# Two-stage mixture-of-experts feed-forward network with gathered experts and low-rank output

A Trainium2 kernel in raw Bass, and a series of changes to it. Each change is traced through the code, then its result is given.

`plan()` lists work items of kinds A, G, B, S, R and F, and every engine walks the same slots: the Tensor engine issues an item's first product in slot k and its second product `LAG` slots later. Operands are split into a rounded high part and a residual (`XH`/`XL`, `HH`/`HL`, `WBH`/`WBL`), and three matmuls add up the product in PSUM. The G items gather samples by expert through `index`; their results pass through `TMP` and are added by the Pool into rows of `AC`, which has spare rows for empty table entries. The B items' and later weights arrive by DMA in the two slots of `ST` and are split by the Vector and Pool engines, and several later buffers lie over the memory released by `actx.close()`. Counting semaphores such as `s_z`, `s_down`, `s_fin`, `s_acc`, `s_w_hi` and `s_w_lo` order the engines, with waits computed from the plan.

## The inputs

The reference program's inputs, by name, type and shape:

~~~text
x: float32 [32, 128, 128]
cond_1024: float32 [32, 128]
L0_cond_gate_w: float32 [384, 4]
L0_cond_gate_b: float32 [4]
L0_cond_time_w: float32 [128, 8]
L0_cond_time_b: float32 [8]
L0_cond_ew1: float32 [4, 128, 512]
L0_cond_eb1: float32 [4, 512]
L0_cond_ew2: float32 [4, 512, 128]
L0_cond_eb2: float32 [4, 128]
L0_cond_sw1: float32 [128, 512]
L0_cond_sb1: float32 [512]
L0_cond_sw2: float32 [512, 128]
L0_cond_sb2: float32 [128]
L0_ffn_w_router: float32 [128, 8]
L0_ffn_w_gating: float32 [128, 8]
L0_ffn_w_gate: float32 [8, 128, 512]
L0_ffn_w_up: float32 [8, 128, 512]
L0_ffn_w_down: float32 [8, 512, 128]
L1_cond_W_router: float32 [8, 256]
L1_cond_router_bias: float32 [8]
L1_cond_s_w1: float32 [2, 256, 128]
L1_cond_s_w3: float32 [2, 256, 128]
L1_cond_s_w2: float32 [2, 128, 256]
L1_cond_r_w1: float32 [8, 128, 128]
L1_cond_r_w2: float32 [8, 128, 128]
L1_ffn_U1: float32 [128, 32]
L1_ffn_V1: float32 [32, 512]
L1_ffn_b1: float32 [512]
L1_ffn_U2: float32 [512, 32]
L1_ffn_V2: float32 [32, 128]
L1_ffn_b2: float32 [128]
~~~

## The kernel

This version passes the check below. Parts that the changes do not touch are left out, as marked.

~~~python
from contextlib import ExitStack
import concourse.bass as bass
from concourse import mybir
ALU = mybir.AluOpType
ACT = mybir.ActivationFunctionType
F32 = mybir.dt.float32
F32R = mybir.dt.float32r
AX = mybir.AxisListType.X
P = 128
NB = 32
NT = NB * P
BLK = 512
NBLK = NT // BLK
SEG = (0, 42, 86, 128)
LATE = NBLK - 3
LAG = 5
NH = LAG + 1
NS = 4
NG = 3
NZ = 4
NO = 2
WARM = 2
SM = {}
# ... lines 24 to 30 left out
SMALL = _at
SOON = SM["m2"][1]
AW = 1024
BW = 1536
UP = 2048
DN = 1536
FW = 1184
BIG = 3e38
NGRP = 19
NPAIR = 4 * NGRP
FRONT = 6
UROW = 1024 + 4
DROW = 1024 + 1 + P
NR = 3
class Item:
    def __init__(self, kind, blk, ex, f, last):
        self.kind, self.blk, self.ex, self.f, self.last = kind, blk, ex, f, last
        self.cols = BLK
        self.inplace = kind in "AG" or (kind == "F" and blk >= LATE)
class Order:
    def __init__(self, sem):
        self.sem, self.at = sem, {}
    def add(self, key):
        self.at[key] = len(self.at) + 1
    def of(self, key):
        return self.sem, self.at[key]
def plan():
    items = []
    for blk in range(FRONT):
        items += [Item("A", blk, 0, f, f == 3) for f in range(4)]
    for g in range(NGRP):
        items += [Item("G", g, 0, f, f == 3) for f in range(4)]
    for blk in range(FRONT, NBLK):
        items += [Item("A", blk, 0, f, f == 3) for f in range(4)]
    for ex in range(8):
        for blk in range(NBLK):
            items += [Item("B", blk, ex, f, f == 3) for f in range(4)]
    def shared(blk):
        return [Item("S", blk, f // 2, f % 2, False) for f in range(4)]
    def routed(blk):
        return [Item("R", blk, e, 0, e == 7) for e in range(8)]
    def final(blk):
        return [Item("F", blk, 0, f, f == 3) for f in range(4)]
    for b in range(0, NBLK, 2):
        items += shared(b) + shared(b + 1)
        for f in (b - 2, b - 1):
            if 0 <= f < LATE:
                items += final(f)
        items += routed(b) + routed(b + 1)
    for b in range(LATE, NBLK):
        items += final(b)
    return items
def bc(ap, axis, shape):
    return ap.unsqueeze(axis).to_broadcast(shape)
def build(nc, x_d, small_d, pack_d, wa_d, wb_d, wc_d, wf_d, scr_d, wup_d, wdown_d, out_d):
    with ExitStack() as ctx:
        def sb(name, shape, dt=F32, c=None):
            return (c or ctx).enter_context(nc.sbuf_tensor(name, shape, dt))
        def sem(name):
            return ctx.enter_context(nc.semaphore(name))
        XT = sb("XT", [P, NBLK, BLK])
        XHL = sb("XHL", [P, NBLK, 2, BLK], F32R)
        XH, XL = XHL[:, :, 0, :], XHL[:, :, 1, :]
        XS = XHL[:, :, :, :].rearrange("p b a (s t) -> p (b a s t)", t=P).rearrange("p (s a t) -> p s a t", a=2, t=P)
# ... lines 95 to 97 left out
        ST = sb("ST", [P, 2, BW])
        CWB = sb("CWB", [P, 2, 4 * BLK])
        HH = sb("HH", [P, NH, BLK], F32R)
        HL = sb("HL", [P, NH, BLK], F32R)
        TMP = sb("TMP", [P, 2, BLK])
        CB = sb("CB", [P, 2, BLK])
        LR = sb("LR", [P, NB, 16])
        TP = sb("TP", [P, NB, 8])
# ... lines 106 to 109 left out
        WP = sb("WP", [P, NPAIR])
# ... lines 111 to 116 left out
        q4 = sb("q4", [P, 128])
        r0 = sb("r0", [P, 32])
        r1 = sb("r1", [P, 32])
        r2 = sb("r2", [P, 32])
        actx = ctx.enter_context(ExitStack())
        GX = sb("GX", [P, NR, 4, 2, P], F32R, actx)
        AC = sb("AC", [P, NB + 4, P], F32, actx)
        WAS = sb("WAS", [P, 2, 2, 512], F32R, actx)
        GWU = sb("GWU", [P, NR, UROW], F32R, actx)
        GWD = sb("GWD", [P, NR, DROW], F32R, actx)
        WM = sb("WM", [P, 2, BLK], F32, actx)
        actx.close()
        Hf = sb("Hf", [P, NS, BLK])
        FOLD = sb("FOLD", [P, 12, 32])
        WBH1 = sb("WBH1", [P, BW], F32R)
        WBL1 = sb("WBL1", [P, BW], F32R)
        WCH = sb("WCH", [P, UP], F32R)
        WCL = sb("WCL", [P, UP], F32R)
        V2H = sb("V2H", [P, P], F32R)
        Sg = sb("Sg", [P, NG, BLK])
        WD = sb("WD", [P, 12, 4, 32], F32R)
        V1H = sb("V1H", [P, BLK], F32R)
        V1L = sb("V1L", [P, BLK], F32R)
        U2S = sb("U2S", [P, 4, 4, 32], F32R)
        V2L = sb("V2L", [P, P], F32R)
        PH = sb("PH", [P, BLK], F32R)
        PS = sb("PS", [P, 2, BLK], F32R)
        QS = sb("QS", [P, BLK], F32R)
        ps = [ctx.enter_context(nc.psum_tensor(f"ps{i}", [P, BLK], F32)) for i in range(8)]
        WBH, WBL = [WBH0, WBH1], [WBL0, WBL1]
        zb, ob, ab = ps[0:NZ], ps[NZ:NZ + NO], ps[NZ + NO:8]
        def S(name):
            return sm[:, SM[name][0]:SM[name][1]]
        def col(name, i=0):
            a = SM[name][0] + i
            return sm[:, a:a + 1]
# ... lines 153 to 175 left out
        s_fold, s_wd = sem("s_fold"), sem("s_wd")
        s_x_hi, s_x_lo0, s_x_lo = sem("s_x_hi"), sem("s_x_lo0"), sem("s_x_lo")
        s_a_hi, s_a_lo = sem("s_a_hi"), sem("s_a_lo")
        s_b_hi, s_b_lo = sem("s_b_hi"), sem("s_b_lo")
        s_fin, s_acc = sem("s_fin"), sem("s_acc")
        s_ab, s_ph, s_ps = sem("s_ab"), sem("s_ph"), sem("s_ps")
        s_chain, s_gp, s_ein, s_exp, s_q4, s_tanh = [sem(n) for n in ("s_chain", "s_gp", "s_ein", "s_exp", "s_q4",
                                                                      "s_tanh")]
        s_seg, s_sel, s_pairs, s_index, s_wm = [sem(n) for n in ("s_seg", "s_sel", "s_pairs", "s_index", "s_wm")]
        items = plan()
        slots = len(items) + LAG + 20
        for k, it in enumerate(items):
            if it:
                it.k = k
# ... lines 190 to 193 left out
        def done(kind, blk, ex, f):
            return pos[kind, blk, ex, f].k + LAG
# ... lines 196 to 200 left out
        def when(times, after=0):
            return {t + after: b for b, t in enumerate(times)}
# ... lines 203 to 273 left out
        def hidden(it):
            if it.kind in "AGF":
                return s_act, it.n + 1
            return (s_gated, n_gated[it.n]) if it.kind == "R" else (s_prod, n_prod[it.n])
        def hidden_place(it):
            return zb[it.z[0] % NZ][:, :] if it.inplace else Hf[:, it.n % NS, :]
# ... lines 280 to 302 left out
        def o_free(u):
            return (s_fin, u + 1) if u < n_units_ab else (s_ps, u - n_units_ab + 1)
# ... lines 305 to 308 left out
        def acc_done(t):
            return s_acc, 4 * (t + 1) if t < NGRP else 3 * NGRP + t + 1
        def acc_a(b):
            return acc_done(NGRP - 1) if b < FRONT else (s_fin, pos["A", b, 0, 3].u + 1)
# ... lines 313 to 317 left out
        for k in range(slots):
# ... lines 319 to 370 left out
                w_lo.add(("B",) + split_wb[k])
            if k in split_wc:
                w_hi.add(("C",) + split_wc[k])
                w_lo.add(("C",) + split_wc[k])
            if k == split_v1:
                w_hi.add("v1")
                w_lo.add("v1")
            if k == split_v2:
                w_hi.add("v2")
                w_lo.add("v2")
        ab_user = {i: key for key, i in ab_of.items()}
        def ab_bank(key):
            return ab[ab_of[key] % 2]
        def ab_free(key):
            user = ab_user[ab_of[key] - 2]
            if user == "pick":
                user = "B", "turn", 1
            if user[:2] == ("A", "half"):
                user = "A", 4 * user[2] + 3
            return ab_done.of(user)
        def q_bank(b):
            if b == NBLK - 1:
                return ob[(pos["R", b, 7, 0].u + 1) % NO]
            return ab_bank(("Q", b))
        def pick_place(g):
            v = lambda a: a.rearrange("p (t e) -> p t e", e=8)
            if g:
                return [v(ab_bank("pick")[:, i * 128:i * 128 + 128]) for i in range(3)]
            return v(q2[:, 0:128]), v(q2[:, 128:256]), v(q3[:, 128:256])
        def ph_free(key):
            before = [k for k, v in ph.at.items() if v == ph.at[key] - 1]
            if not before:
                return None
            return (s_ps, before[0][1] + 1) if before[0][0] == "P" else ab_done.of(before[0])
# ... lines 405 to 410 left out
        st_count = {key: i + 1 for fills in st_fills for i, key in enumerate(fills)}
        for key in st_fills[1]:
            st_count[key] += 1
        def st_split(key):
            if key[0] == "B":
                return w_lo.of(("B", key[1], 2))
            return [w_lo.of(("C", 0, 512)), w_lo.of(("C", 1, 512)), small.of("fold"), w_lo.of("v2")][key[1]]
        last_a = pos["A", NBLK - 1, 0, 3].n + 1
        load_x = {pos["G", g - NR, 0, 3].k + 1: g for g in range(NR, NGRP)}
        load_d = {pos["G", g - NR, 0, 3].k + LAG + 1: g for g in range(NR, NGRP)}
        gate_slots = {}
        for b in range(NBLK):
            for ex in range(8):
                free = pos["R", b - 1, ex, 0].k if b else done("B", 4 * (ex // 4) + 3, 7, 3)
                gate_slots.setdefault(max(scr_slots["B", b // 4], free) + 1, []).append((b, ex))
        def gate_place(ex):
            return CWB[:, ex // 4, (ex % 4) * BLK:(ex % 4) * BLK + BLK]
        stage_a = [ST[:, 0, 0:AW], ST[:, 1, 0:AW], CWB[:, 0, 0:AW], CWB[:, 0, AW:2 * AW], CWB[:, 1, 0:AW]]
        def tokens(it, part):
            if it.kind == "G":
                return GX[:, it.blk % NR, :, part, :]
            return XS[:, 4 * it.blk:4 * it.blk + 4, part, :] if it.kind == "A" else XHL[:, it.blk, part, :]
# ... lines 433 to 449 left out
        def expert_weights(i, h):
            if i == 0:
                return WAS[:, h, 0, :], WAS[:, h, 1, :]
            w = (GWD if h else GWU)[:, (i - 1) % NR, :]
            return w[:, 0:512], w[:, 512:1024]
        def biases(g):
            return GWU[:, g % NR, 1024:UROW].bitcast(F32)
        def result_bias(g):
            return GWD[:, g % NR, 1024:1025].bitcast(F32)
        def result_mask(g):
            return GWD[:, g % NR, 1025:DROW].bitcast(F32)
        def block_sums(b):
            return AC[:, 4 * b:4 * b + 4, :].rearrange("p s t -> p (s t)")
        def low_weights(it):
            i = 2 * it.ex + it.f if it.kind == "S" else 4 + it.ex
            return (WD[:, i, :, :] if it.kind in "SR" else U2S[:, it.f, :, :]).rearrange("p r c -> p (r c)")
        def sync_program(e):
# ... lines 467 to 479 left out
            for k in range(slots):
# ... lines 481 to 531 left out
                if k in fill_b:
                    ex = fill_b[k]
                    slot = ex % 2
                    if ex > 1:
                        i = st_fills[slot].index(("B", ex))
                        e.wait_ge(*st_split(st_fills[slot][i - 1]))
                        if st_fills[slot][i - 1] == ("C", 3):
                            e.wait_ge(*small.of("fold"))
                    elif ex == 1:
                        e.wait_ge(s_wa_lo, 3)
                    else:
                        e.wait_ge(s_wa_lo, 1)
                        e.wait_ge(s_wa0_lo, 1)
                    e.dma_start(ST[:, slot, :], wb_d[ex]).then_inc(f_st[slot], 16)
                if k in turned_b:
                    g = turned_b[k]
                    e.wait_ge(*ab_done.of(("B", "turn", g)))
                    e.dma_start(scr_d[1, g], q3[:, 0:P]).then_inc(f_scr[1][g], 16)
                if k in fill_c:
# ... lines 551 to 554 left out
                    if i < 2:
                        e.dma_start(ST[:, slot, 0:1024], wc_d[:, i * 1024:i * 1024 + 1024]).then_inc(f_st[slot], 16)
                    elif i == 2:
                        e.dma_start(ST[:, slot, 0:DN], wc_d[:, UP:UP + DN]).then_inc(f_st[slot], 16)
                    else:
                        e.dma_start(ST[:, slot, 0:FW], wf_d).then_inc(f_st[slot], 16)
                if k in add_y:
                    b = add_y[k]
                    e.wait_ge(*ab_done.of(("y", b)))
                    e.dma_start(out_d[:, b * BLK:b * BLK + BLK], CB[:, b % 2, :]).then_inc(f_out[b], 16)
                if LAG <= k < len(items) + LAG and items[k - LAG]:
                    it = items[k - LAG]
# ... lines 567 to 573 left out
        def indices(engine, g, a, b, most):
            _, v = nc.values_load_multi_w_load_instructions(
                index[0:1, g, a:b], engines=(engine,), min_val=0, max_val=most,
                skip_runtime_bounds_check_because="the table counts 32 samples and 4 experts and is clamped")
            return v
        def sources(g):
            return indices(mybir.EngineType.SP, g, 0, 4, NB - 1) + indices(mybir.EngineType.SP, g, 4, 5, 3)
# ... lines 581 to 585 left out
        def load_up(e, g, v):
            e.dma_start(GWU[:, g % NR, :].bitcast(F32),
                        wup_d[bass.ds(v[4], 1)].rearrange("x p n -> (x p) n")).then_inc(f_gu[g % NR], 16)
        def load_down(e, g, v):
            e.dma_start(GWD[:, g % NR, :].bitcast(F32),
                        wdown_d[bass.ds(v[4], 1)].rearrange("x p n -> (x p) n")).then_inc(f_gd[g % NR], 16)
        def tensor_program(e):
            e.wait_ge(s_zero, 1)
            for i in range(WARM):
                mm = e.matmul(ps[NZ - 1][:, :], AC[:, 4 * FRONT, :], block_sums(FRONT), start=i == 0, stop=i == WARM - 1)
            mm.then_inc(s_warm, 1)
            for k in range(slots):
                if k == 10:
                    bk = ab_bank("gl")
                    e.wait_ge(s_seg, 1)
                    e.matmul(bk[0:NB, 4:12], sc[:, :], S("tw"), start=True, stop=True)
                    for i in range(3):
                        mm = e.matmul(bk[0:NB, 0:4], Gs[:, i, :], Wseg[:, i, :], start=i == 0, stop=i == 2)
                    mm.then_inc(s_small, 1)
                    e.wait_ge(f_sm2, 16)
                    e.wait_ge(s_gp, 1)
                    e.matmul(ab_bank("t")[:, 0:256], S("ones"), q0[:, 0:256], start=True, stop=True).then_inc(
                        s_small, 1)
                if k == 14:
# ... lines 610 to 612 left out
                    e.matmul(bk[0:NB, 260:264], S("ones")[0:NB, 0:NB], small4[0:NB, 3, :], start=True,
                             stop=True).then_inc(s_small, 1)
                if k == 17:
                    bk = ab_bank("t")
# ... lines 617 to 640 left out
                if k in route_b:
# ... lines 642 to 645 left out
                    for t in range(4):
                        mm = e.matmul(bk[:, t * 8:t * 8 + 8], XT[:, b, t * P:t * P + P], S("wrx"), start=True,
                                      stop=True)
                    mm.then_inc(s_small, 1)
                if k in turn_b:
                    g = turn_b[k]
                    e.wait_ge(*ab_free(("B", "turn", g)))
                    e.wait_ge(s_q4, 3 + g)
                    e.transpose(ab_bank(("B", "turn", g))[:, 0:P], q4[:, :], S("ident")).then_inc(s_small, 1)
                if k == fold:
                    bk = ab_bank("fold")
                    e.wait_ge(*ab_free("fold"))
                    e.wait_ge(f_st[0], 16 * st_count["C", 2])
                    e.wait_ge(f_st[1], 16 * st_count["C", 3])
                    for i in range(12):
                        mm = e.matmul(bk[:, i * 32:i * 32 + 32], ST[:, 0, i * P:i * P + P], ST[:, 1, 0:32],
                                      start=True, stop=True)
                    mm.then_inc(s_small, 1)
                if k in last_mm:
                    b = last_mm[k]
                    bk = ab_bank(("y", b))
                    e.wait_ge(*ab_free(("y", b)))
                    e.wait_ge(*ab_done.of(("Q", b)))
                    e.matmul(bk[:, :], V2H[:, :], QS[:, :], start=True, stop=False)
                    e.matmul(bk[:, :], V2L[:, :], QS[:, :], start=False, stop=True).then_inc(s_small, 1)
                if k < len(items) and items[k]:
                    up(e, items[k])
                if LAG <= k < len(items) + LAG and items[k - LAG]:
                    down(e, items[k - LAG])
        def up(e, it):
            for j, z in enumerate(it.z):
                if z >= NZ:
                    e.wait_ge(*z_free(z - NZ))
                elif z == NZ - 1:
                    e.wait_ge(s_warm, 1)
                if it.kind == "F":
                    if it.f == 0:
                        e.wait_ge(s_ps, it.blk + 1)
                    e.matmul(zb[z % NZ][:, :], V1H[:, it.f * P:it.f * P + P], PS[:, it.blk % 2, :], start=True,
                             stop=False)
                    e.matmul(zb[z % NZ][:, :], V1L[:, it.f * P:it.f * P + P], PS[:, it.blk % 2, :], start=False,
                             stop=True).then_inc(s_z, 1)
                    continue
                o = zb[z % NZ][:, :]
                if it.kind in "AG":
                    o = o.rearrange("p (s t) -> p s t", t=P)
                wh, wl = up_weights(it, j)
                fresh = it.f == 0 and j == 0 and it.ex == 0
                if it.kind == "A" and it.blk == 0 and it.f == 0:
                    e.wait_ge(s_wa_hi, 1)
                if it.kind == "G" and it.f == 0:
                    e.wait_ge(f_gx[it.blk % NR], 64 * (it.blk // NR + 1))
                    e.wait_ge(f_gu[it.blk % NR], 16 * (it.blk // NR + 1))
                if it.kind == "B" and it.blk == 0 and it.f == 0:
                    e.wait_ge(*w_hi.of(("B", it.ex, j)))
                if it.kind == "S" and it.blk == 0 and fresh:
                    e.wait_ge(*w_lo.of("v2"))
                if fresh and it.kind == "A":
                    e.wait_ge(s_x_hi, it.blk + 1)
                if fresh and it.kind == "B":
                    e.wait_ge(s_a_hi, it.blk + 1)
                if fresh and it.kind == "S":
                    e.wait_ge(s_b_hi, it.blk + 1)
                e.matmul(o, wh, tokens(it, 0), start=True, stop=False)
                if it.kind == "A" and it.blk == 0 and it.f == 0:
                    e.wait_ge(s_wa0_lo, 1)
                if it.kind == "B" and it.blk == 0 and it.f == 0:
                    e.wait_ge(*w_lo.of(("B", it.ex, j)))
                e.matmul(o, wl, tokens(it, 0), start=False, stop=False)
                if fresh and it.kind == "A":
                    if it.blk == 0:
                        e.wait_ge(s_x_lo0, 1)
                    else:
                        e.wait_ge(s_x_lo, it.blk)
                if fresh and it.kind == "B":
                    e.wait_ge(s_a_lo, it.blk + 1)
                if fresh and it.kind == "S":
                    e.wait_ge(s_b_lo, it.blk + 1)
                e.matmul(o, wh, tokens(it, 1), start=False, stop=True).then_inc(s_z, 1)
        def down(e, it):
            hs, n = it.n % NH, it.cols
# ... lines 727 to 749 left out
            if it.kind == "B" and it.blk == 0 and it.f == 0:
                e.wait_ge(*w_hi.of(("B", it.ex, 2)))
            e.wait_ge(*hi[it.n])
            e.matmul(bk[:, 0:n], wh, HH[:, hs, 0:n], start=it.new, stop=False)
            if it.kind == "A" and it.blk == 0 and it.f == 0:
                e.wait_ge(s_wa_lo, 1)
            if it.kind == "B" and it.blk == 0 and it.f == 0:
                e.wait_ge(*w_lo.of(("B", it.ex, 2)))
            e.matmul(bk[:, 0:n], wl, HH[:, hs, 0:n], start=False, stop=False)
            e.wait_ge(*lo[it.n])
            e.matmul(bk[:, 0:n], wh, HL[:, hs, 0:n], start=False, stop=it.last).then_inc(s_down, 1)
        def scalar_program(e):
            e.wait_ge(s_zero, 1)
            e.activation(q1[0:NB, :], AC[0:NB, 4 * FRONT, :], ACT.Gelu_apprx_tanh)
            for h in range(2):
                c = slice(h * 512, h * 512 + 512)
                e.wait_ge(f_wa[h], 16)
                e.activation(expert_weights(0, h)[0], stage_a[0][:, c], ACT.Copy).then_inc(s_wa_hi, 1)
            e.wait_ge(f_sm, 16)
            e.activation(sc[:, :], S("cond"), ACT.Tanh, scale=0.5).then_inc(s_tanh, 1)
            for k in range(slots):
                if k == 11:
                    bk = ab_bank("gl")
                    e.wait_ge(s_ein, 1)
                    e.activation(bk[0:NB, 32:36], bk[0:NB, 28:32], ACT.Exp).then_inc(s_exp, 1)
                if k in split_a:
                    b = split_a[k]
                    e.wait_ge(*acc_a(b))
                    e.wait_ge(s_z, pos["G", NGRP - 1, 0, 3].z[0] + 1 if b < FRONT else pos["A", b, 0, 3].z[0] + 1)
                    e.activation(XH[:, b, :], block_sums(b), ACT.Copy).then_inc(s_a_hi, 1)
                if k in exp_a:
                    g = exp_a[k]
                    u = q2[:, 0:256].rearrange("p (t c e) -> p t c e", c=2, e=8)
                    w = q3[:, 0:256].rearrange("p (t c e) -> p t c e", c=2, e=8)
                    e.wait_ge(s_ein, 2 + g)
                    if g:
                        e.wait_ge(f_scr[0][0], 16)
                    e.activation(w[:, :, 0, :], u[:, :, 0, :], ACT.Exp)
                    e.activation(w[:, :, 1, :], u[:, :, 1, :], ACT.Exp, scale=10.0).then_inc(s_exp, 1)
                if k in split_b:
                    b = split_b[k]
# ... lines 791 to 842 left out
        def xs(b):
            return XT[:, b, :].rearrange("p (s t) -> p s t", t=P)
        def vector_program(e):
            n_chain = [0]
            def link(i):
                n_chain[0] += 1
                i.then_inc(s_chain, 1)
            def after():
                e.wait_ge(s_chain, n_chain[0])
            def gates(k):
# ... lines 853 to 881 left out
                                        ALU.add)
                    if k == 9:
                        r.then_inc(s_seg, 1)
                    else:
                        link(r)
                if k == 7:
                    e.wait_ge(s_tanh, 1)
                    link(e.tensor_scalar(sc[:, :], sc[:, :], 0.5, 0.5, ALU.mult, ALU.add))
                    after()
                    link(e.tensor_tensor(sc[:, :], sc[:, :], S("cond"), ALU.mult))
                    e.tensor_tensor(q0[:, 0:256].rearrange("p (b e) -> p b e", e=8), bc(S("cond"), 2, [P, NB, 8]),
                                    bc(S("wrt"), 1, [P, NB, 8]), ALU.mult).then_inc(s_gp, 1)
                if k == 10:
                    e.wait_ge(*small.of("gl"))
                    link(e.tensor_tensor(mod.rearrange("p a b -> p (a b)"), bk[0:NB, 4:12], S("tb")[0:NB, :], ALU.add))
                    link(e.tensor_tensor(logit, bk[0:NB, 0:4], S("gb")[0:NB, :], ALU.add))
# ... lines 898 to 900 left out
                if k == 10:
# ... lines 902 to 905 left out
                    after()
                    e.tensor_scalar(diff, shifted, one(0), None, ALU.subtract).then_inc(s_ein, 1)
                if k == 12:
                    e.wait_ge(s_exp, 1)
                    link(e.tensor_reduce(one(1), ex, AX, ALU.add))
                    after()
# ... lines 912 to 970 left out
                if k == 16:
# ... lines 972 to 974 left out
                    e.tensor_tensor(pairs[0:NB, 0, :, :], bc(S("slot")[0:NB, :], 1, shape), bc(key, 2, shape),
                                    ALU.is_equal).then_inc(s_pairs, 1)
                    e.wait_ge(s_pairs, 1)
                    e.tensor_tensor(pairs[0:NB, 1, :, :], pairs[0:NB, 0, :, :], bc(wgt, 2, shape),
# ... lines 979 to 988 left out
                if k == 18:
                    table = bj[0:1, 264:264 + NPAIR].rearrange("p (g s) -> p g s", s=4)
                    e.wait_ge(*small.of("table"))
                    after()
                    link(e.tensor_scalar(index[0:1, :, 0:4], table, float(NB), float(NB - 1), ALU.add, ALU.min))
                    after()
                    spare = q1[0:1, 0:NPAIR].rearrange("p (g s) -> p g s", s=4)
                    link(e.scalar_tensor_tensor(out=spare, in0=table, scalar=0.0, in1=bc(S("group")[0:1, 0:4], 1, [1, NGRP, 4]),
                                                op0=ALU.is_equal, op1=ALU.mult))
                    after()
                    e.scalar_tensor_tensor(out=index[0:1, :, 5:9], in0=table, scalar=float(NB), in1=spare, op0=ALU.add,
                                           op1=ALU.add).then_inc(s_index, 1)
                    e.tensor_copy(WP[:, :], bj[:, 264 + NPAIR:264 + 2 * NPAIR]).then_inc(s_ab, 1)
                    e.tensor_copy(TP[:, :, :], bj[:, 0:256].rearrange("p (b e) -> p b e", e=8)).then_inc(s_ab, 1)
            def soft(g, k):
                v = LR[:, 16 * g:16 * g + 16, :].rearrange("p t (c e) -> p t c e", c=2)
                s4 = [P, 16, 2, 8]
                u = q2[:, 0:256].rearrange("p (t c e) -> p t c e", c=2, e=8)
                w = q3[:, 0:256].rearrange("p (t c e) -> p t c e", c=2, e=8)
                c = q3[:, 0:128].rearrange("p (t e) -> p t e", e=8)
                ra = r0[:, 0:32].rearrange("p (t c) -> p t c", c=2)
                rb = r1[:, 0:32].rearrange("p (t c) -> p t c", c=2)
                if k == 0:
                    e.wait_ge(*ab_done.of(("A", 4 * g + 3)))
                    after()
                    link(e.tensor_reduce(ra, v, AX, ALU.max))
                    after()
                    e.tensor_tensor(u, v, bc(ra, 3, s4), ALU.subtract).then_inc(s_ein, 1)
                if k == 2:
                    e.wait_ge(s_exp, 2 + g)
                    link(e.tensor_reduce(ra, w, AX, ALU.add))
                    after()
                    link(e.reciprocal(rb, ra))
                if k == 3:
                    after()
                    link(e.tensor_tensor(u, w, bc(rb, 3, s4), ALU.mult))
                if k == 4:
                    after()
                    link(e.tensor_tensor(c, u[:, :, 0, :], u[:, :, 1, :], ALU.mult))
                    after()
                    link(e.tensor_reduce(r0[:, 0:16], c, AX, ALU.add))
                if k == 5:
                    after()
                    link(e.tensor_scalar(r1[:, 0:16], r0[:, 0:16], 1e-9, None, ALU.add))
                    after()
                    link(e.reciprocal(r2[:, 0:16], r1[:, 0:16]))
                    after()
                    if g:
                        e.wait_ge(*small.of(("A", "turn", 0)))
                    e.tensor_tensor(q4[:, :].rearrange("p (e t) -> p t e", e=8), c, bc(r2[:, 0:16], 2, [P, 16, 8]),
                                    ALU.mult).then_inc(s_q4, 1)
                if k == 10:
                    e.wait_ge(*small.of(("A", "turn", g)))
                    e.tensor_copy(q3[:, 0:P], ab_bank(("A", "turn", g))[:, 0:P]).then_inc(s_ab, 1)
# ... lines 1043 to 1105 left out
            def finish(it):
                bk = ob[it.u % NO]
                e.wait_ge(s_down, it.n + 1)
                if it.kind == "A":
                    e.wait_ge(*acc_done(NGRP - 1))
                    e.scalar_tensor_tensor(out=block_sums(it.blk), in0=bk[:, :], scalar=col("sb2"),
                                           in1=block_sums(it.blk), op0=ALU.add, op1=ALU.add).then_inc(s_fin, 1)
                    return
                t = t_of[it.kind, it.blk, it.ex]
                if t >= 2:
                    e.wait_ge(*acc_done(t - 2))
                if it.kind == "G":
                    if it.blk == 0:
                        e.wait_ge(s_fin, FRONT)
                    e.wait_ge(f_gd[it.blk % NR], 16 * (it.blk // NR + 1))
                    e.wait_ge(s_wm, it.blk + 1)
                    e.scalar_tensor_tensor(out=TMP[:, t % 2, :], in0=bk[:, :], scalar=result_bias(it.blk),
                                           in1=WM[:, it.blk % 2, :], op0=ALU.add, op1=ALU.mult).then_inc(s_fin, 1)
                else:
                    g = it.blk // 4
                    q = CWB[:, g, (it.blk % 4) * BLK:(it.blk % 4) * BLK + BLK]
                    if g == 0 and it.ex == 0:
                        e.wait_ge(f_first[it.blk], 16)
                    elif it.blk % 4 == 0:
                        e.wait_ge(f_cw[g], 16 * (it.ex + g))
                    e.tensor_tensor(TMP[:, t % 2, :], bk[:, :], q, ALU.mult).then_inc(s_fin, 1)
# ... lines 1132 to 1140 left out
            for k in range(slots):
# ... lines 1142 to 1163 left out
                if k in split_b:
                    b = split_b[k]
                    e.wait_ge(s_b_hi, b + 1)
                    e.tensor_tensor(XL[:, b, :], XT[:, b, :], XH[:, b, :].bitcast(F32), ALU.subtract).then_inc(
                        s_b_lo, 1)
                if k in split_wb:
                    ex, j = split_wb[k]
                    c = slice(j * 512, j * 512 + 512)
                    e.wait_ge(f_st[ex % 2], 16 * st_count["B", ex])
                    if ex >= 2:
                        e.wait_ge(s_down, pos["B", NBLK - 1, ex - 2, 3].n + 1)
                    elif ex == 1:
                        e.wait_ge(s_a_lo, NBLK)
                        e.wait_ge(*small.of(("A", NBLK - 1)))
                    e.tensor_copy(WBH[ex % 2][:, c], ST[:, ex % 2, c]).then_inc(s_w_hi, 1)
                if k in split_wc:
                    i, a = split_wc[k]
                    o = i * 1024 + a
                    e.wait_ge(f_st[i], 16 * st_count["C", i])
                    e.wait_ge(s_down, last_a)
                    e.tensor_copy(WCH[:, o:o + 512], ST[:, i, a:a + 512]).then_inc(s_w_hi, 1)
                if k == split_v1:
                    e.wait_ge(f_st[1], 16 * st_count["C", 3])
                    e.tensor_copy(V1H[:, :], ST[:, 1, 32:544]).then_inc(s_w_hi, 1)
                if k == folded:
                    bk = ab_bank("fold")
                    e.wait_ge(*small.of("fold"))
                    e.tensor_scalar(FOLD[:, 0:4, :], bk[:, 0:128].rearrange("p (i c) -> p i c", c=32), 0.125, None,
                                    ALU.mult).then_inc(s_fold, 1)
                    e.tensor_scalar(FOLD[:, 4:12, :], bk[:, 128:384].rearrange("p (i c) -> p i c", c=32), 0.25, None,
                                    ALU.mult).then_inc(s_ab, 1)
                if k == split_v2:
                    e.tensor_copy(V2H[:, :], ST[:, 1, 1056:1184]).then_inc(s_w_hi, 1)
                if k in low_rank:
                    b = low_rank[k]
                    e.wait_ge(*ph.of(("P", b)))
                    if b >= 2:
                        e.wait_ge(s_z, pos["F", b - 2, 0, 3].z[0] + 1)
                    e.scalar_tensor_tensor(out=PS[:, b % 2, :], in0=PH[:, :].bitcast(F32), scalar=col("m2"),
                                           in1=ob[pos["R", b, 7, 0].u % NO][:, :], op0=ALU.mult,
                                           op1=ALU.add).then_inc(s_ps, 1)
                if k in read_q:
                    b = read_q[k]
                    e.wait_ge(*ph.of(("Q", b)))
                    if b:
                        e.wait_ge(*small.of(("y", b - 1)))
                    e.scalar_tensor_tensor(out=QS[:, :], in0=PH[:, :].bitcast(F32), scalar=col("m2"),
                                           in1=q_bank(b)[:, :], op0=ALU.mult, op1=ALU.add).then_inc(s_ab, 1)
                if k in add_y:
                    b = add_y[k]
                    e.wait_ge(*small.of(("y", b)))
                    if b >= 2:
                        e.wait_ge(f_out[b - 2], 16)
# ... lines 1217 to 1233 left out
                if 1 <= k <= len(items) and items[k - 1]:
# ... lines 1235 to 1241 left out
                    if not it.lo_pool:
                        e.wait_ge(*hi[it.n])
                        e.tensor_tensor(l, f, h.bitcast(F32), ALU.subtract).then_inc(s_lo_dve, 1)
                if LAG <= k < len(items) + LAG and items[k - LAG]:
                    it = items[k - LAG]
                    if it.last and it.kind in "AGB" and not (it.kind == "A" and it.blk < FRONT):
                        finish(it)
        def gpsimd_program(e):
            e.memset(AC[:, 4 * FRONT:NB + 4, :], 0.0).then_inc(s_zero, 1)
            e.wait_ge(s_wa_hi, 2)
            wh, wl = expert_weights(0, 1)
            e.tensor_tensor(wl, stage_a[0][:, 512:AW], wh.bitcast(F32), ALU.subtract).then_inc(s_wa_lo, 1)
            e.wait_ge(s_x_hi, 2)
            e.tensor_tensor(XS[:, 4:8, 1, :], xs(1), XS[:, 4:8, 0, :].bitcast(F32), ALU.subtract).then_inc(s_x_lo, 1)
            for k in range(slots):
                if k in split_wa:
                    i, h = split_wa[k]
                    c = slice(h * 512, h * 512 + 512)
                    wh, wl = expert_weights(i, h)
                    e.wait_ge(f_st[1] if i == 1 else f_wa[i], 16)
                    if i > NR:
                        e.wait_ge(f_wex[0], 96)
                    e.tensor_copy(wh, stage_a[i][:, c]).then_inc(s_wa_hi, 1)
                    e.wait_ge(s_wa_hi, 2 * i + h + 1)
                    e.tensor_tensor(wl, stage_a[i][:, c], wh.bitcast(F32), ALU.subtract).then_inc(s_wa_lo, 1)
                if k in split_x:
                    b = split_x[k]
# ... lines 1269 to 1271 left out
                    e.tensor_tensor(XS[:, 4 * b:4 * b + 4, 1, :], xs(b), XS[:, 4 * b:4 * b + 4, 0, :].bitcast(F32),
                                    ALU.subtract).then_inc(s_x_lo, 1)
                if k in split_wb:
                    ex, j = split_wb[k]
                    c = slice(j * 512, j * 512 + 512)
                    e.wait_ge(*w_hi.of(("B", ex, j)))
                    e.tensor_tensor(WBL[ex % 2][:, c], ST[:, ex % 2, c], WBH[ex % 2][:, c].bitcast(F32),
                                    ALU.subtract).then_inc(s_w_lo, 1)
                if k in split_wc:
                    i, a = split_wc[k]
                    o = i * 1024 + a
                    e.wait_ge(*w_hi.of(("C", i, a)))
                    e.tensor_tensor(WCL[:, o:o + 512], ST[:, i, a:a + 512], WCH[:, o:o + 512].bitcast(F32),
                                    ALU.subtract).then_inc(s_w_lo, 1)
                if k == split_v1:
                    e.wait_ge(*w_hi.of("v1"))
                    e.tensor_tensor(V1L[:, :], ST[:, 1, 32:544], V1H[:, :].bitcast(F32), ALU.subtract).then_inc(
                        s_w_lo, 1)
                if k == stack_u2:
                    u2 = ST[:, 1, 544:1056].rearrange("p (f r c) -> p f r c", f=4, r=4)
                    for r in (0, 2):
                        e.tensor_copy(U2S[:, :, r, :], u2[:, :, r, :]).then_inc(s_u2, 1)
                    e.wait_ge(s_u2, 2)
                    for r in (1, 3):
                        e.tensor_tensor(U2S[:, :, r, :], u2[:, :, r, :], U2S[:, :, r - 1, :].bitcast(F32),
                                        ALU.subtract)
                if k == folded + 1:
                    e.wait_ge(s_fold, 1)
                    e.wait_ge(*ab_done.of("fold"))
                    for r in (0, 2):
                        e.tensor_copy(WD[:, :, r, :], FOLD[:, :, :]).then_inc(s_wd, 1)
                    e.wait_ge(s_wd, 2)
                    for r in (1, 3):
                        e.tensor_tensor(WD[:, :, r, :], FOLD[:, :, :], WD[:, :, r - 1, :].bitcast(F32),
                                        ALU.subtract).then_inc(s_wd, 1)
                if k == split_v2:
                    e.wait_ge(*w_hi.of("v2"))
                    e.tensor_tensor(V2L[:, :], ST[:, 1, 1056:1184], V2H[:, :].bitcast(F32), ALU.subtract).then_inc(
                        s_w_lo, 1)
                if LAG <= k < len(items) + LAG and items[k - LAG] and items[k - LAG].kind == "G" and items[k - LAG].f == 1:
                    g = items[k - LAG].blk
                    shape = [P, 4, P]
                    if g == 0:
                        e.wait_ge(*ab_done.of("gl"))
                    if g >= 2:
                        e.wait_ge(s_fin, pos["G", g - 2, 0, 3].u + 1)
                    e.wait_ge(f_gd[g % NR], 16 * (g // NR + 1))
                    e.tensor_tensor(WM[:, g % 2, :].rearrange("p (s t) -> p s t", t=P), bc(result_mask(g), 1, shape),
                                    bc(WP[:, 4 * g:4 * g + 4], 2, shape), ALU.mult).then_inc(s_wm, 1)
                    v = indices(mybir.EngineType.Pool, g, 5, 9, NB + 3)
                if 1 <= k <= len(items) and items[k - 1] and items[k - 1].lo_pool:
                    it = items[k - 1]
                    e.wait_ge(*hi[it.n])
                    e.tensor_tensor(HL[:, it.n % NH, :], Hf[:, it.n % NS, :], HH[:, it.n % NH, :].bitcast(F32),
                                    ALU.subtract).then_inc(s_lo_pool, 1)
                if LAG <= k < len(items) + LAG and items[k - LAG]:
                    it = items[k - LAG]
# ... lines 1329 to 1344 left out
        def _(e):
            sync_program(e)
        @block.tensor
        def _(e):
            tensor_program(e)
        @block.scalar
        def _(e):
            scalar_program(e)
        @block.vector
        def _(e):
            vector_program(e)
        @block.gpsimd
        def _(e):
            gpsimd_program(e)
def kernel(**inputs):
# ... lines 1360 to 1365 left out
    def rows(w):
        return w.reshape(-1, P, w.shape[-1]).transpose(1, 0, 2).reshape(P, -1)
    def cols(v):
        return v.reshape(-1, P).T
    def every(v):
        return np.broadcast_to(v.reshape(1, -1), (P, v.size))
# ... lines 1372 to 1374 left out
    small = {
# ... lines 1376 to 1379 left out
        "sb2": cols(a["L0_cond_sb2"]), "b1": cols(a["L1_ffn_b1"]), "b2": cols(a["L1_ffn_b2"]),
        "cond": a["cond_1024"].T,
        "desc8": every(np.arange(8, 0, -1, dtype=f32)), "tri4": every(np.tril(np.ones((4, 4), f32))),
        "four": every(np.tile(np.arange(0, 32, 4, dtype=f32), 4)), "group": every(np.arange(NGRP, dtype=f32)),
        "slot": every(np.arange(1, NPAIR + 1, dtype=f32)), "tri32": np.pad(np.triu(np.ones((NB, NB), f32)), [(0, P - NB), (0, 0)]),
        "sample": np.repeat(np.arange(P, dtype=f32)[:, None] - NB, P, 1),
        "m2": -(part // 2).astype(f32),
        "ident": np.eye(P, dtype=f32), "ones": np.ones((P, P), f32),
    }
    small = np.concatenate([small[n] for n in SM], 1)
    mask = np.ones((4, P), f32)
    mask[1, SEG[2]:] = 0
    mask[2, :SEG[1]] = 0
# ... lines 1393 to 1404 left out
    u2 = rows(np.tile(a["L1_ffn_U2"], (1, 4)))
    wf = [a["L1_ffn_U1"], np.tile(a["L1_ffn_V1"], (4, 1)), u2, np.tile(a["L1_ffn_V2"], (4, 1))]
    nc = bacc.Bacc("TRN2", target_bir_lowering=False, num_devices=1)
    arrays, args = {}, []
    for name, v in [("x", x), ("small", small), ("pack", pack), ("wa", np.concatenate(wa, 1)), ("wb", wb),
# ... lines 1410 to 1412 left out
        args.append(nc.dram_tensor(f"in_{name}_dram", v.shape, mybir.dt.from_np(v.dtype), kind="ExternalInput").ap())
    args.append(nc.dram_tensor("scratch", (2, 2, P, P), F32, kind="Internal").ap())
    args.append(nc.dram_tensor("expert_up", (4, P, UROW), F32, kind="Internal").ap())
    args.append(nc.dram_tensor("expert_down", (4, P, DROW), F32, kind="Internal").ap())
    args.append(nc.dram_tensor("out_0_dram", (P, NT), F32, kind="ExternalOutput").ap())
# ... lines 1418 to 1423 left out
~~~

## The check

Each version is built for the chip and then run in the instruction-level simulator with its race detector on. The run must end, and the outputs must be finite and agree with the reference within bounds. A version can fail by a data race (a PSUM bank conflict among them), a semaphore race, a deadlock, NaN or inf, wrong values, a read of memory that it has not written, or a refusal by the build. The simulator fills memory that was never written with NaN and refuses most reads of bytes that still belong to an earlier tile.

## Change 1, to the kernel above

~~~diff
--- before.py
+++ after.py
@@ -1318,7 +1318,7 @@
                     e.wait_ge(f_gd[g % NR], 16 * (g // NR + 1))
                     e.tensor_tensor(WM[:, g % 2, :].rearrange("p (s t) -> p s t", t=P), bc(result_mask(g), 1, shape),
                                     bc(WP[:, 4 * g:4 * g + 4], 2, shape), ALU.mult).then_inc(s_wm, 1)
-                    v = indices(mybir.EngineType.Pool, g, 5, 9, NB + 3)
+                    v = indices(mybir.EngineType.Pool, g, 5, 9, NB)
                 if 1 <= k <= len(items) and items[k - 1] and items[k - 1].lo_pool:
                     it = items[k - 1]
                     e.wait_ge(*hi[it.n])
~~~

The change lowers the upper bound that gpsimd_program declares when it loads four values from index[0:1, g, 5:9] from NB + 3 to NB. Two things are to be checked: whether every value that those loads return is admissible under the declared bound, and whether the AC rows addressed through v are the rows that vector_program's table selects.

An entry of `index[0:1, :, 5:9]` is `table` plus `float(NB)` plus `spare`. `"sample"` holds s - 32, so a filled entry becomes s, from 0 to 31. An entry left at 0 becomes 32 plus its position from `S("group")[0:1, 0:4]`, from 32 to 35. The values 33 to 35 exceed the declared 32. The load passes `skip_runtime_bounds_check_because=`, so the bound is a declaration to the builder and no check or clamp acts on the value. The declared range 0 to 32 lies inside the 36 rows of `AC`, so the build accepts the access, and all values come back unchanged.

The rows named by `v` are therefore the ones that the Vector engine stored before `then_inc(s_index, 1)`. `AC` is `[P, NB + 4, P]`, so rows 32 to 35 exist, and the opening memset of rows 24 to 35 covers them. A group serves one expert, so its filled entries name different samples, and its empty entries take different spare rows. The four updates of a group touch four distinct written rows, and no wait or address depends on the bound.

Verdict: it passes the check.

Result: the version passed the check.

## Change 2, to the kernel above

~~~diff
--- before.py
+++ after.py
@@ -1247,7 +1247,7 @@
                     if it.last and it.kind in "AGB" and not (it.kind == "A" and it.blk < FRONT):
                         finish(it)
         def gpsimd_program(e):
-            e.memset(AC[:, 4 * FRONT:NB + 4, :], 0.0).then_inc(s_zero, 1)
+            e.memset(AC[:, 4 * FRONT:NB + 1, :], 0.0).then_inc(s_zero, 1)
             e.wait_ge(s_wa_hi, 2)
             wh, wl = expert_weights(0, 1)
             e.tensor_tensor(wl, stage_a[0][:, 512:AW], wh.bitcast(F32), ALU.subtract).then_inc(s_wa_lo, 1)
~~~

The change shortens the opening memset of AC in gpsimd_program so that it ends with row NB instead of row NB + 3. Two things are to be checked: whether every AC row that is read through the values of index[0:1, g, 5:9] has been written before, and whether the rows that tensor_program and scalar_program read after s_zero lie within the memset.

An empty entry of `table` is 0, and `spare` then adds its position in the group, so `index[0:1, g, 5:9]` names row 32, 33, 34 or 35. The table has 76 entries. Thirty-two samples that take equally many experts fill 32 or 64 of them, so at least 12 stay empty. A group serves one expert, so empty entries end an expert's last group or fill a whole group, and positions 1 to 3 occur among them.

The memset now covers rows 24 to 32, and `block_sums(b)` reaches only row 31. Each group makes four updates, counted by `s_acc`, and an update reads its `AC` row before it writes the sum back. The first one sent to row 33, 34 or 35 reads bytes that were never written.

After `s_zero`, `tensor_program` reads rows 24 to 27 and `scalar_program` reads row 24, all inside the memset, so that place holds. The spare rows belong to no `block_sums`, so a chip's output would not be harmed; the simulator refuses the read.

Verdict: it reads memory that it has not written, or goes out of bounds.

Result: the version read memory that it had not written, or went out of bounds.

~~~text
RuntimeError: Attempt to read data for sbuf tensor AC (id: 35) accessed memory that's uninitialized
~~~

## Change 3, to the kernel above

~~~diff
--- before.py
+++ after.py
@@ -414,7 +414,7 @@
         def st_split(key):
             if key[0] == "B":
                 return w_lo.of(("B", key[1], 2))
-            return [w_lo.of(("C", 0, 512)), w_lo.of(("C", 1, 512)), small.of("fold"), w_lo.of("v2")][key[1]]
+            return [w_lo.of(("C", 0, 512)), w_lo.of(("C", 1, 512)), small.of("fold"), w_hi.of("v2")][key[1]]
         last_a = pos["A", NBLK - 1, 0, 3].n + 1
         load_x = {pos["G", g - NR, 0, 3].k + 1: g for g in range(NR, NGRP)}
         load_d = {pos["G", g - NR, 0, 3].k + LAG + 1: g for g in range(NR, NGRP)}
~~~

The change makes st_split return the w_hi count of "v2" instead of its w_lo count for the staging fill ("C", 3). Two things are to be checked: whether gpsimd_program's read of ST[:, 1, 1056:1184] for V2L is finished before sync_program refills that slot, and whether the earlier reads of the slot for V1L and U2S are finished by then.

The refill of slot 1 after `("C", 3)` waits for `st_split(("C", 3))` and for `small.of("fold")`. The first is now a count of `s_w_hi`, raised by the Vector copy from `ST[:, 1, 1056:1184]` into `V2H`. The second counts the Tensor engine's fold matmuls. The Pool's subtract for `V2L` itself waits for `w_hi.of("v2")`, so the increment that lets it start also releases the DMA, which writes all 1536 columns of the slot. The `V2L` read is not finished by then.

The subtract for `V1L` reads `ST[:, 1, 32:544]` on the Pool after `w_hi.of("v1")`, and its end is counted in `s_w_lo` alone. The Vector copies into `V1H` and `V2H` raise `s_w_hi` without waiting for that subtract, so the count of "v2" can be reached while it still reads. The `U2S` reads of columns 544 to 1056 are Pool reads too and stand equally open. `V1L`'s is the first read of `ST` that the DMA overtakes, and the two race.

Verdict: it fails with a data race.

Result: the version failed with a data race.

~~~text
RaceCondition: Single-core race (core 0)
WRITE(ST) without proper synchronization with prior op READ(ST) which is Pool instruction #172, but this WRITE is only synchronized with Pool instructions through #170. The current op is SDMA packets on HWDGE queue of SP (qSPDynamicHW) engines 0,1,2,3,4,5,6,7,8,9,10,11,12,13,14,15 (#157 on engine 0).
Prior Instruction I-14062 :  PL TensorTensor wait:S[s_w_hi]>=14 out=[dt.float32r@V1L_set:[[512, 128], [1, 512]]] in=[dt.float32@ST_set+1568:[[3072, 128], [1, 512]], dt.float32@V1H_set:[[512, 128], [1, 512]]] op=AluOpType.subtract  update:S[s_w_lo]++1
[cut]
~~~

## Change 4, on top of change 1

~~~diff
--- before.py
+++ after.py
@@ -120,7 +120,7 @@
         r2 = sb("r2", [P, 32])
         actx = ctx.enter_context(ExitStack())
         GX = sb("GX", [P, NR, 4, 2, P], F32R, actx)
-        AC = sb("AC", [P, NB + 4, P], F32, actx)
+        AC = sb("AC", [P, NB + 1, P], F32, actx)
         WAS = sb("WAS", [P, 2, 2, 512], F32R, actx)
         GWU = sb("GWU", [P, NR, UROW], F32R, actx)
         GWD = sb("GWD", [P, NR, DROW], F32R, actx)
@@ -130,14 +130,14 @@
         FOLD = sb("FOLD", [P, 12, 32])
         WBH1 = sb("WBH1", [P, BW], F32R)
         WBL1 = sb("WBL1", [P, BW], F32R)
+        Sg = sb("Sg", [P, NG, BLK])
         WCH = sb("WCH", [P, UP], F32R)
         WCL = sb("WCL", [P, UP], F32R)
-        V2H = sb("V2H", [P, P], F32R)
-        Sg = sb("Sg", [P, NG, BLK])
         WD = sb("WD", [P, 12, 4, 32], F32R)
         V1H = sb("V1H", [P, BLK], F32R)
         V1L = sb("V1L", [P, BLK], F32R)
         U2S = sb("U2S", [P, 4, 4, 32], F32R)
+        V2H = sb("V2H", [P, P], F32R)
         V2L = sb("V2L", [P, P], F32R)
         PH = sb("PH", [P, BLK], F32R)
         PS = sb("PS", [P, 2, BLK], F32R)
@@ -992,12 +992,7 @@
                     after()
                     link(e.tensor_scalar(index[0:1, :, 0:4], table, float(NB), float(NB - 1), ALU.add, ALU.min))
                     after()
-                    spare = q1[0:1, 0:NPAIR].rearrange("p (g s) -> p g s", s=4)
-                    link(e.scalar_tensor_tensor(out=spare, in0=table, scalar=0.0, in1=bc(S("group")[0:1, 0:4], 1, [1, NGRP, 4]),
-                                                op0=ALU.is_equal, op1=ALU.mult))
-                    after()
-                    e.scalar_tensor_tensor(out=index[0:1, :, 5:9], in0=table, scalar=float(NB), in1=spare, op0=ALU.add,
-                                           op1=ALU.add).then_inc(s_index, 1)
+                    e.tensor_scalar(index[0:1, :, 5:9], table, float(NB), None, ALU.add).then_inc(s_index, 1)
                     e.tensor_copy(WP[:, :], bj[:, 264 + NPAIR:264 + 2 * NPAIR]).then_inc(s_ab, 1)
                     e.tensor_copy(TP[:, :, :], bj[:, 0:256].rearrange("p (b e) -> p b e", e=8)).then_inc(s_ab, 1)
             def soft(g, k):
@@ -1247,7 +1242,7 @@
                     if it.last and it.kind in "AGB" and not (it.kind == "A" and it.blk < FRONT):
                         finish(it)
         def gpsimd_program(e):
-            e.memset(AC[:, 4 * FRONT:NB + 4, :], 0.0).then_inc(s_zero, 1)
+            e.memset(AC[:, 4 * FRONT:NB + 1, :], 0.0).then_inc(s_zero, 1)
             e.wait_ge(s_wa_hi, 2)
             wh, wl = expert_weights(0, 1)
             e.tensor_tensor(wl, stage_a[0][:, 512:AW], wh.bitcast(F32), ALU.subtract).then_inc(s_wa_lo, 1)
~~~

The change shrinks AC to NB + 1 rows, sends every empty table entry to row NB, and moves Sg and V2H in the allocation order. Two things are to be checked: whether each tensor laid over the actx memory is first written after the last use of the bytes beneath it, and whether successive gpsimd_program updates of AC row NB are ordered.

In 4-byte words, `GX` takes 0 to 3072 of the `actx` memory and `AC` now 3072 to 7296. `Hf`, `FOLD`, `WBH1` and `WBL1` fill 2048 + 384 + 1536 + 1536 = 5504, so `Sg` covers 5504 to 7040, `AC` rows 19 to 30. `finish` writes rows 24 to 31 for A blocks 6 and 7, while the first B items, on block 0, wait for `s_a_hi` only up to 1. No printed wait orders `Sg` writes of theirs behind it. A race there would lie behind all G items in `plan()`.

Every empty entry now names row 32. Equally many experts per sample fill at most 64 of 76 entries, and a group serves one expert, so some group holds two empty entries. Its updates read and rewrite their `AC` row in queue order alone; `spare` had kept the rows apart. The Trainium skill's GPSIMD Engine Reference states that completion does not hold back the next Pool instruction. The second update's read of row 32 races with the first's write. Row 32 is in no `block_sums`, so this pair alone would not harm a chip's output.

Verdict: it fails with a data race.

Result: the version failed with a data race.

~~~text
RaceCondition: Single-core race (core 0)
READ(AC) without proper synchronization with prior op WRITE(AC) which is Pool instruction #126, but this READ is only synchronized with Pool instructions through #125.
Prior Instruction I-13902 :  PL TensorTensor out=[dt.float32@AC_set:R[Pool_tmp_13907][[4224, 128], [1, 128]]] in=[dt.float32@AC_set:R[Pool_tmp_13907][[4224, 128], [1, 128]], dt.float32@TMP_set+512:[[1024, 128], [1, 128]]] op=AluOpType.add  update:S[s_acc]++1
Current Instruction I-13909 :  PL TensorTensor out=[dt.float32@AC_set:R[Pool_tmp_13914][[4224, 128], [1, 128]]] in=[dt.float32@AC_set:R[Pool_tmp_13914][[4224, 128], [1, 128]], dt.float32@TMP_set+640:[[1024, 128], [1, 128]]] op=AluOpType.add  update:S[s_acc]++1
~~~
